# A change to a kernel

A Trainium2 kernel in raw Bass. Each change is traced through the code before it is run; then its result is given, and at the end why.

## The inputs

From the reference program:

~~~python
kernel_name = 'mk_conv_attn_hybrid_d2_conv_nchw256_r4_d4c63b'
~~~

The reference program's inputs, by name, type and shape:

~~~text
x: float32 [4, 64, 16, 16]
L0_conv_proj1_w: float32 [64, 64]
L0_conv_proj1_b: float32 [64]
L0_conv_conv0_w: float32 [64, 1, 5, 5]
L0_conv_conv0_b: float32 [64]
L0_conv_inproj_w: float32 [64, 64]
L0_conv_inproj_b: float32 [64]
L0_conv_dw_w: float32 [64, 1, 3, 3]
L0_conv_dw_b: float32 [64]
L0_conv_ln_g: float32 [64]
L0_conv_ln_b: float32 [64]
L0_conv_off_w: float32 [64, 144]
L0_conv_off_b: float32 [144]
L0_conv_mask_w: float32 [64, 72]
L0_conv_mask_b: float32 [72]
L0_conv_outproj_w: float32 [64, 64]
L0_conv_outproj_b: float32 [64]
L0_conv_conv_w: float32 [64, 64]
L0_conv_conv_b: float32 [64]
L0_conv_proj2_w: float32 [64, 64]
L0_conv_proj2_b: float32 [64]
L1_attn_att_w: float32 [192]
L1_attn_z_w: float32 [64, 128]
L1_attn_z_b: float32 [64]
L1_attn_r_w: float32 [64, 128]
L1_attn_r_b: float32 [64]
L1_attn_f_w: float32 [64, 128]
L1_attn_f_b: float32 [64]
L1_ffn_router_w: float32 [8, 64]
L1_ffn_w1: float32 [8, 64, 64]
L1_ffn_b1: float32 [8, 64]
L1_ffn_w2: float32 [8, 64, 64]
L1_ffn_b2: float32 [8, 64]
~~~

## The kernel

This version passes the check below. Parts that the changes do not touch are left out, as marked.

~~~python
from contextlib import ExitStack
import concourse.bass as bass
from concourse import mybir
ALU = mybir.AluOpType
ACT = mybir.ActivationFunctionType
AX_X = mybir.AxisListType.X
F32 = mybir.dt.float32
BF16 = mybir.dt.bfloat16
I32 = mybir.dt.int32
P = 128
B, C, H, W = 4, 64, 16, 16
BL = 2
BH = B // BL
HW = H * W
# ... lines 15 to 17 left out
NPT = K3 * K3
XL = 4
XQ = W // XL
XG = XL * G
VW = XL * C
OM = 3 * G * NPT
E = 8
EP = E // 2
K5 = 5
# ... lines 27 to 34 stand in the diff
QB = 4
PARTS = 3
# ... lines 37 to 45 stand in the diff
    ("base", 2 * NPT * XL), ("grid", W),
]
COL = {}
_at = 0
for _name, _width in FIELDS:
# ... lines 51 to 53 left out
CUTS = [0, COL["ident2"][0], COL["inproj"][0], COL["outproj_t"][0], COL["w1"][0], NCOL]
def conv_attn_moe(nc, A_x, A_w, v_dram, out):
    ctx = ExitStack()
    with ctx:
        def sb(name, shape, dt=F32):
            return ctx.enter_context(nc.sbuf_tensor(name, shape, dt))
        def sem(name):
            return ctx.enter_context(nc.semaphore(name))
        wts = sb("wts", [P, NCOL])
        def w(name, a=0, b=None, p0=0, p1=P):
            at, width = COL[name]
            return wts[p0:p1, at + a:at + (width if b is None else b)]
# ... lines 66 to 72 stand in the diff
        w_oc = sb("w_oc", [P, P])
        b_oc = sb("b_oc", [P, 1])
        w2c = sb("w2c", [P, P])
# ... lines 76 to 83 stand in the diff
        h_dense = sb("h_dense", [P, BL, HW])
        acc3 = sb("acc3", [P, BL, HW])
        sq = sb("sq", [P, BL, HW])
        lnv = sb("lnv", [P, BL, HW])
# ... lines 88 to 90 left out
        v_tok = sb("v_tok", [P, BL, VW])
        v_win = sb("v_win", [P, BL, K5, VWX * C])
        lg = sb("lg", [P, BL, NPT, XG])
        lmax = sb("lmax", [P, BL, XG])
        lsub = sb("lsub", [P, BL, NPT, XG])
        prob = sb("prob", [P, BL, NPT * XG])
# ... lines 97 to 108 left out
        N5, N3 = 25 - PE5 - DVE5, 9 - PE3 - DVE3
        scaled5 = tap_room[:, :, 0:N5 * HW].rearrange("p b (k n) -> p b k n", k=N5)
        scaled3 = tap_room[:, :, N5 * HW:(N5 + N3) * HW].rearrange("p b (k n) -> p b k n", k=N3)
        part5 = tap_room[:, :, (N5 + N3) * HW:(N5 + N3 + 1) * HW]
        part3 = tap_room[:, :, (N5 + N3 + 1) * HW:(N5 + N3 + 2) * HW]
# ... lines 114 to 116 left out
        xb = sb("xb", [P, BL, HW])
# ... lines 118 to 154 left out
        sq2 = late(HW)
# ... lines 156 to 171 left out
        NT = IT * BH
# ... lines 173 to 178 left out
        p1 = sb("p1", [P, BL, NT, E])
        rest = sb("rest", [P, BL, NT, E])
# ... lines 181 to 190 left out
        comb = sb("comb", [P, BL, NT, E])
        crest = sb("crest", [P, BL, NT, E])
        cparts = sb("cparts", [P, BL, NT, PARTS, E], BF16)
        comb_t = sb("comb_t", [PARTS * E, BL, BH * HW], BF16)
        ps = ctx.enter_context(nc.psum_tensor("ps", [P, BL * QB, 512], F32))
        def bank(bl, i):
            return ps[:, bl * QB + i, :]
# ... lines 198 to 202 left out
        idle_set = sem("idle_set")
        diag5_set = sem("diag5_set")
        cen3_set = sem("cen3_set")
        cenh_set = sem("cenh_set")
# ... lines 207 to 212 stand in the diff
        scaled3_done = sem("scaled3_done")
        xb_ready = sem("xb_ready")
        conv5_done = sem("conv5_done")
        h_ready = sem("h_ready")
        h_copied = sem("h_copied")
        combos_done = sem("combos_done")
        combos_copied = sem("combos_copied")
        d1_done = sem("d1_done")
        v_done = sem("v_done")
        v_copied = sem("v_copied")
        sq1_done = sem("sq1_done")
        var1_done = sem("var1_done")
        ln1_done = sem("ln1_done")
        rstd1_done = sem("rstd1_done")
        xn_done = sem("xn_done")
        x1_done = sem("x1_done")
        off_done = sem("off_done")
# ... lines 230 to 236 stand in the diff
        psum_done = sem("psum_done")
        rsum_done = sem("rsum_done")
        ym_done = sem("ym_done")
        terms_done = sem("terms_done")
# ... lines 241 to 257 left out
        sq2_done = sem("sq2_done")
        var2_done = sem("var2_done")
# ... lines 260 to 304 left out
        res_done = sem("res_done")
        out_stored = sem("out_stored")
        w_loaded = [sem(f"w_loaded{i}") for i in range(len(CUTS) - 1)]
        acc5_step = [sem(f"acc5_step{bl}") for bl in range(BL)]
# ... lines 309 to 314 stand in the diff
        slow_loaded = [sem(f"slow_loaded{bl}") for bl in range(BL)]
        def grid(ap):
            return ap.rearrange("p (y x) -> p y x", y=H)
        def tokens(tile, bl, bh, xl):
            p0, p1_ = half(bh)
            return tile[p0:p1_, bl, xl:HW:XL]
# ... lines 321 to 324 left out
        def msk_ps(bl):
            return om_ps(bl)[:, :, 2 * NPT * G:OM].rearrange("p x (q g) -> p q x g", g=G)
        def points(ap):
            return ap.rearrange("p (q x g) -> p q x g", x=XL, g=G)
# ... lines 329 to 334 left out
        def _(sp):
            sp.dma_start(x_in[:, :, :], A_x).then_inc(x_loaded, 16)
            for i in (1, 3):
                sp.dma_start(wts[:, CUTS[i]:CUTS[i + 1]], A_w[:, CUTS[i]:CUTS[i + 1]]).then_inc(w_loaded[i], 16)
# ... lines 339 to 342 left out
            for bl in range(BL):
                sp.wait_ge(v_copied, bl + 1)
                for bh in range(BH):
                    p0, p1_ = half(bh)
                    inside = v_dram[BL * bh + bl, 2:2 + H, 2:2 + W, :].rearrange("y (q x) c -> y q (x c)", q=XQ)
                    sp.dma_start(inside, v_tok[p0:p1_, bl, :]).then_inc(v_stored[bl], 16)
                sp.wait_ge(v_stored[bl], 16 * BH)
                for dy in range(K5):
                    for bh in range(BH):
                        p0, p1_ = half(bh)
                        rows = bass.AP(v_dram.tensor, v_dram[BL * bh + bl, dy].offset,
                                       [[VP * C, H], [VW, XQ], [1, VWX * C]])
                        sp.dma_start(v_win[p0:p1_, bl, dy, :], rows).then_inc(v_windowed[bl], 16)
# ... lines 356 to 360 left out
        def _(pool):
            g = nc.gpsimd
            g.memset(upad[:, :, :, :], 0.0).then_inc(pads_zero, 1)
            g.memset(ones[:, :], 1.0).then_inc(ones_set, 1)
            g.memset(hpad[:, :, :, :], 0.0).then_inc(pads_zero, 1)
            g.memset(zeros[:, :], 0.0).then_inc(zeros_set, 1)
            pool.wait_ge(w_loaded[0], 16)
            pool.wait_ge(w_loaded[1], 16)
            g.tensor_tensor(cen3[:, :, :], w("center").unsqueeze(1).broadcast_to([P, PE3, P]),
                            w("w3", 0, PE3).unsqueeze(2).broadcast_to([P, PE3, P]), ALU.mult).then_inc(cen3_set, 1)
            for i, name in enumerate(("b_r", "b_f")):
                g.tensor_scalar(half_rf[:, i:i + 1], w(name), 0.5, None, ALU.mult).then_inc(half_set, 1)
            def add_scaled(scaled, count, part, step, ready):
                for k in range(1, count):
                    for bl in range(BL):
                        pool.wait_ge(ready, BL * k + bl + 1)
                        if k > 1:
                            pool.wait_ge(step[bl], k - 1)
                        g.tensor_tensor(part[:, bl, :], scaled[:, bl, 0, :] if k == 1 else part[:, bl, :],
                                        scaled[:, bl, k, :], ALU.add).then_inc(step[bl], 1)
            add_scaled(scaled5, N5, part5, part5_step, scaled5_done)
            add_scaled(scaled3, N3, part3, part3_step, scaled3_done)
            g.tensor_scalar(cenh[:, :], w("center"), 0.5, None, ALU.mult).then_inc(cenh_set, 1)
# ... lines 384 to 397 stand in the diff
                g.tensor_tensor(terms[:, bl, K3 - 1, :, :], ym[:, bl, :, :],
                                hat[:, bl, K3 - 1, 0, :].unsqueeze(1).broadcast_to([P, K3, NPT * XG]),
                                ALU.mult).then_inc(side_terms_done, 1)
            def merge(bl):
                for dy in range(MERGED[bl]):
                    pool.wait_ge(prod_done, K5 * bl + dy + 1)
                    into = prod[:, bl, dy, 0:2, :]
                    g.tensor_tensor(into, into, prod[:, bl, dy, 3:5, :], ALU.add).then_inc(merge_done, 1)
            for bl in range(BL):
                side_terms(bl)
            for bl in range(BL):
# ... lines 409 to 411 left out
                with pool.If(is_far > 0):
# ... lines 413 to 434 left out
                    with pool.Fori(0, H) as y:
                        for bh in range(BH):
                            p0, p1_ = half(bh)
                            row = v_dram[BL * bh + bl].rearrange("y x c -> y (x c)")[bass.ds(y + 2, 1),
                                                                                      2 * C:(2 + W) * C]
                            pool.dma_start(s_v[p0:p1_, :], row.broadcast_to([64, W * C])).then_inc(slow_loaded[bl], 16)
# ... lines 441 to 466 left out
            for bl in range(BL):
                pool.wait_ge(x2_done, bl + 1)
                pool.wait_ge(t2_done, bl + 1)
                g.tensor_tensor(base_out[:, bl, :], t2[:, bl, :], x2[:, bl, :], ALU.add).then_inc(base_done, 1)
        @block.scalar
        def _(act):
            a = nc.scalar
            LN_EXP = "natural_log_exp_and_others"
            act.dma_start(wts[:, CUTS[0]:CUTS[1]], A_w[:, CUTS[0]:CUTS[1]]).then_inc(w_loaded[0], 16)
            for i in (2, 4):
                act.dma_start(wts[:, CUTS[i]:CUTS[i + 1]], A_w[:, CUTS[i]:CUTS[i + 1]]).then_inc(w_loaded[i], 16)
            a.preload_act_table(ACT.Gelu)
            act.wait_ge(w_loaded[0], 16)
            act.wait_ge(pads_zero, 1)
            for bl in range(BL):
                act.wait_ge(proj1_done, bl + 1)
                a.activation(upad[:, bl, 2:2 + H, 2:2 + W], grid(bank(bl, 0)[:, 0:HW]), ACT.Gelu,
                             bias=w("b_proj1")).then_inc(u_ready, 1)
            a.preload_act_table_set(LN_EXP)
            def scale_taps(first, count, side, padded, weights, scaled, done):
                for k in range(count):
                    y0, x0 = (first + k) // side, (first + k) % side
                    for bl in range(BL):
                        a.activation(grid(scaled[:, bl, k, :]), padded[:, bl, y0:y0 + H, x0:x0 + W], ACT.Copy,
# ... lines 491 to 505 stand in the diff
            def inverse_std(bl, log, dst, ready, between, done):
                act.wait_ge(ready, bl + 1)
                at = HW if between is ln1_done else 0
                a.activation(log[:, bl, :], bank(bl, 1)[:, at:at + HW], ACT.Ln, bias=w("eps")).then_inc(between, 1)
# ... lines 510 to 518 stand in the diff
            a.preload_act_table(ACT.Gelu)
            for bl in range(BL):
                act.wait_ge(xn_done, bl + 1)
# ... lines 522 to 527 stand in the diff
                             ACT.Copy).then_inc(lg_copied, 1)
# ... lines 529 to 542 stand in the diff
                             bias=w("minus_one"), accum_out=over_sum[:, bl:bl + 1]).then_inc(over_done, 1)
            def samples(bl):
                act.wait_ge(sT_done, bl + 1)
                a.activation(samp_t[:, bl, :].rearrange("p (q x) -> p x q", x=XL),
                             bank(bl, 0)[:, 0:HW].rearrange("p (x q) -> p x q", x=XL), ACT.Copy).then_inc(sT_copied, 1)
            def copy_tokens(bl):
                act.wait_ge(xtok_done, bl + 1)
                both_it = bank(bl, 2).rearrange("p (t c) -> p t c", t=IT)
                a.activation(a_col[:, bl, :, :], both_it[:, :, P:P + BH], ACT.Copy).then_inc(acol_copied, 1)
                a.activation(xh_tok[:, bl, :, :], both_it[:, :, 0:P], ACT.Copy).then_inc(xtok_copied, 1)
            def softmax_exp(bl):
                act.wait_ge(nbias_done, bl + 1)
                for bh in range(BH):
                    for it in range(IT):
                        a.activation(pr[:, bl, bh * IT + it, :], bank(bl, bh)[:, it * HW:(it + 1) * HW], ACT.Exp,
                                     bias=nbias[:, bl, it, bh:bh + 1],
                                     accum_out=prsum[:, bl, it, bh:bh + 1]).then_inc(exp_done, 1)
            def copy_turned(bl):
                act.wait_ge(pT_done, 2 * bl + 1)
                a.activation(prT[:, bl, 0, :], bank(bl, 3), ACT.Copy).then_inc(pT_copied_act, 1)
            def copy_att(bl):
                act.wait_ge(att_done, bl + 1)
                a.activation(att[:, bl, :], bank(bl, 0)[:, 0:HW], ACT.Copy).then_inc(att_copied, 1)
            def gates(bl):
                act.wait_ge(gates_done, 3 * bl + 1)
                a.activation(rt[:, bl, :], bank(bl, 1)[:, 0:HW], ACT.Tanh, bias=half_rf[:, 0:1],
                             scale=0.5).then_inc(r_done, 1)
                act.wait_ge(gates_done, 3 * bl + 2)
                a.activation(zt[:, bl, :], bank(bl, 2)[:, 0:HW], ACT.Tanh, bias=w("b_z")).then_inc(z_done, 1)
                act.wait_ge(gates_done, 3 * bl + 3)
                a.activation(ft[:, bl, :], bank(bl, 3)[:, 0:HW], ACT.Tanh, bias=half_rf[:, 1:2],
                             scale=0.5).then_inc(f_done, 1)
# ... lines 575 to 601 left out
            for bl in range(BL):
                act.wait_ge(rsub_done, bl + 1)
                a.activation(rexp[:, bl, :, :], rsub[:, bl, :, :], ACT.Exp).then_inc(rexp_done, 1)
            a.preload_act_table(ACT.Gelu)
            for ep in range(EP):
                for bl in range(BL):
                    act.wait_ge(hid_done, ep * BL + bl + 1)
                    a.activation(h_act[:, bl, ep, :].rearrange("p (b n) -> p b n", b=BH),
                                 ps[:, bl * QB:bl * QB + BH, 0:HW], ACT.Gelu,
                                 bias=w("b1", ep, ep + 1)).then_inc(gelu_done, 1)
        @block.vector
        def _(dve):
            v = nc.vector
            v.memset(idle[:, :], 0.0).then_inc(idle_set, 1)
            dve.wait_ge(w_loaded[0], 16)
            v.tensor_tensor(diag5[:, :, :], w("ident").unsqueeze(1).broadcast_to([P, PE5, P]),
                            w("w5", 0, PE5).unsqueeze(2).broadcast_to([P, PE5, P]), ALU.mult).then_inc(diag5_set, 1)
            def taps(first, count, side, acc, padded, weights, bias, step, ready):
                for k in range(first, first + count):
                    for bl in range(BL):
                        src = padded[:, bl, k // side:k // side + H, k % side:k % side + W]
                        to = grid(acc[:, bl, :])
                        if k == first:
                            dve.wait_ge(ready, bl + 1)
                            v.tensor_scalar(to, src, w(weights, k, k + 1), w(bias), ALU.mult,
                                            ALU.add).then_inc(step[bl], 1)
                        else:
# ... lines 629 to 634 stand in the diff
                dve.wait_ge(conv5_done, bl + 1)
                dve.wait_ge(acc5_step[bl], DVE5)
# ... lines 637 to 645 stand in the diff
                                ALU.max).then_inc(lmax_done, 1)
                dve.wait_ge(lmax_done, bl + 1)
                v.tensor_tensor(lsub[:, bl, :, :], lg[:, bl, :, :],
                                lmax[:, bl, :].unsqueeze(1).broadcast_to([P, NPT, XG]),
                                ALU.subtract).then_inc(lsub_done, 1)
# ... lines 651 to 659 stand in the diff
                                prob[:, bl, :].unsqueeze(1).broadcast_to([P, K3, NPT * XG]),
                                ALU.mult).then_inc(ym_done, 1)
                dve.wait_ge(ym_done, bl + 1)
                for jx in range(K3 - 1):
                    v.tensor_tensor(terms[:, bl, jx, :, :], ym[:, bl, :, :],
                                    hat[:, bl, jx, 0, :].unsqueeze(1).broadcast_to([P, K3, NPT * XG]),
                                    ALU.mult).then_inc(terms_done, 1)
            def inverse_sum(bl):
                v.tensor_reduce(psum_p[:, bl, :], prob[:, bl, :].rearrange("p (q x) -> p x q", q=NPT), AX_X,
                                ALU.add).then_inc(psum_done, 1)
                dve.wait_ge(psum_done, bl + 1)
                v.reciprocal(rsum[:, bl, :], psum_p[:, bl, :]).then_inc(rsum_done, 1)
            def products(bl, dy):
# ... lines 673 to 675 left out
                row = v_win[:, bl, dy, 0:VW]
                win = bass.AP(row.tensor, row.offset, [list(row.ap[0]), [C, K5], [GC, XG], [1, GC]])
                v.tensor_tensor(prod[:, bl, dy, :, :].rearrange("p d (x c) -> p d x c", c=GC), win,
                                a5_rows(bl, dy, dy + 1)[:, 0].unsqueeze(3).broadcast_to([P, K5, XG, GC]),
                                ALU.mult).then_inc(prod_done, 1)
# ... lines 681 to 683 left out
            def normalise(bl):
                dve.wait_ge(sum_done, bl + 1)
                dve.wait_ge(rsum_done, bl + 1)
                v.tensor_tensor(samp[:, bl, :].rearrange("p (x c) -> p x c", c=GC),
                                bank(bl, 2)[:, 0:VW].rearrange("p (x c) -> p x c", c=GC),
                                rsum[:, bl, :].unsqueeze(2).broadcast_to([P, XG, GC]), ALU.mult).then_inc(samp_done, 1)
            def gate_u(bl):
                dve.wait_ge(attn0_done, bl + 1)
                dve.wait_ge(u_ready, bl + 1)
                dve.wait_ge(combos_copied, 1)
                v.scalar_tensor_tensor(out=grid(zu[:, bl, :]), in0=grid(bank(bl, 2)[:, 0:HW]), scalar=b_oc[:, 0:1],
                                       in1=upad[:, bl, 2:2 + H, 2:2 + W], op0=ALU.add,
                                       op1=ALU.mult).then_inc(zu_done, 1)
            def copy_t0(bl):
                dve.wait_ge(t0_done, bl + 1)
                dve.wait_ge(xb_ready, 1)
                v.tensor_tensor(t0[:, bl, :], bank(bl, 0)[:, 0:HW], xb[:, bl, :], ALU.add).then_inc(t0_copied, 1)
            def normed2(bl):
                dve.wait_ge(rstd2_done, bl + 1)
                v.tensor_tensor(xh[:, bl, :], bank(bl, 3)[:, 0:HW], rstd2[:, bl, :], ALU.mult).then_inc(xh_done, 1)
                dve.wait_ge(xh_done, bl + 1)
                v.tensor_scalar(q[:, bl, :], xh[:, bl, :], w("wc"), w("wb"), ALU.mult, ALU.add).then_inc(q_done, 1)
            def score_max(bl):
# ... lines 707 to 712 left out
                v.tensor_tensor(a_max[:, bl, :, :], smax[:, bl, :, :], a_col[:, bl, :, :],
                                ALU.add).then_inc(amax_done, 1)
                dve.wait_ge(amax_done, bl + 1)
                v.tensor_tensor(nbias[:, bl, :, :], a_col[:, bl, :, :], a_max[:, bl, :, :],
                                ALU.subtract).then_inc(nbias_done, 1)
            def t0_xh(bl):
                dve.wait_ge(t0_copied, bl + 1)
                dve.wait_ge(xh_done, bl + 1)
                v.scalar_tensor_tensor(out=t0h[:, bl, :], in0=xh[:, bl, :], scalar=0.5, in1=t0[:, bl, :], op0=ALU.mult,
                                       op1=ALU.add).then_inc(t0h_done, 1)
            def inverse_rows(bl):
                for bh in range(BH):
# ... lines 725 to 727 left out
                    for it in range(IT):
                        v.tensor_scalar(norm[:, bl, bh * IT + it, :], w("ident"), prinv[:, bl, it, bh:bh + 1], None,
                                        ALU.mult).then_inc(norm_done, 1)
# ... lines 731 to 733 left out
            def gated(bl):
                dve.wait_ge(r_done, bl + 1)
                v.scalar_tensor_tensor(out=rx_[:, bl, :], in0=rt[:, bl, :], scalar=0.5, in1=xh[:, bl, :], op0=ALU.mult,
                                       op1=ALU.mult).then_inc(rx_done, 1)
                dve.wait_ge(rx_done, bl + 1)
                dve.wait_ge(t0h_done, bl + 1)
                v.tensor_tensor(gsum[:, bl, :], rx_[:, bl, :], t0h[:, bl, :], ALU.add).then_inc(gsum_done, 1)
                dve.wait_ge(z_done, bl + 1)
                dve.wait_ge(f_done, bl + 1)
                v.scalar_tensor_tensor(out=fz_[:, bl, :], in0=ft[:, bl, :], scalar=1.0, in1=zt[:, bl, :], op0=ALU.add,
                                       op1=ALU.mult).then_inc(fz_done, 1)
                dve.wait_ge(fz_done, bl + 1)
                dve.wait_ge(gsum_done, bl + 1)
                v.scalar_tensor_tensor(out=t2[:, bl, :], in0=fz_[:, bl, :], scalar=0.5, in1=gsum[:, bl, :],
                                       op0=ALU.mult, op1=ALU.add).then_inc(t2_done, 1)
            def normed3(bl):
                dve.wait_ge(rstd3_done, bl + 1)
                v.tensor_tensor(x2[:, bl, :], bank(bl, 0)[:, 0:HW], rstd3[:, bl, :], ALU.mult).then_inc(x2_done, 1)
# ... lines 752 to 758 left out
            inverse_sum(0)
            products(0, 2)
            flags(1)
            products(0, 3)
# ... lines 763 to 774 stand in the diff
            normed2(0)
            copy_t0(1)
            normed2(1)
            for bl in range(BL):
# ... lines 779 to 803 left out
            for bl in range(BL):
                dve.wait_ge(route_step[bl], 1)
                v.tensor_tensor(rsub[:, bl, :, :], logits(bl), over_e(rmax, bl), ALU.subtract).then_inc(rsub_done, 1)
# ... lines 807 to 830 left out
            for bl in range(BL):
                dve.wait_ge(route_step[bl], steps[0])
                v.tensor_tensor(cparts[:, bl, :, 2, :], crest[:, bl, :, :], cparts[:, bl, :, 1, :],
                                ALU.subtract).then_inc(comb_done, 1)
            for bl in range(BL):
                dve.wait_ge(combT_done, bl + 1)
                v.tensor_copy(comb_t[:, bl, :],
                              bank(bl, 2).bitcast(BF16)[0:PARTS * E, 0:BH * HW]).then_inc(combT_copied, 1)
            for ep in range(EP):
                for bl in range(BL):
# ... lines 841 to 845 left out
                    v.tensor_tensor(h_cmb[:, bl, ep % 2, :], h_act[:, bl, ep, :], bank(bl, 2),
                                    ALU.mult).then_inc(hcmb_done, 1)
            for bl in range(BL):
                dve.wait_ge(y_done, (EP - 1) * BL + bl + 1)
                dve.wait_ge(base_done, bl + 1)
                v.tensor_tensor(res[:, bl, :], bank(bl, 3)[:, 0:HW], base_out[:, bl, :], ALU.add).then_inc(res_done, 1)
        @block.tensor
        def _(pe):
            def mm(out_, lhsT, rhs, start=True, stop=True):
                return nc.tensor.matmul(out_, lhsT, rhs, start=start, stop=stop, skip_group_check=True)
            def keep_warm(n, into):
                for _ in range(n):
                    mm(into, idle[:, 0:P], idle[:, :])
# ... lines 859 to 861 left out
            pe.wait_ge(w_loaded[0], 16)
            for bl in range(BL):
                mm(bank(bl, 0)[:, 0:HW], w("proj1"), x_in[:, bl, :]).then_inc(proj1_done, 1)
            keep_warm(WARM[1], bank(1, 3))
            pe.wait_ge(diag5_set, 1)
            for bl in range(BL):
                pe.wait_ge(u_ready, bl + 1)
                for k in range(PE5):
                    last = mm(grid(bank(bl, 1)[:, 0:HW]), diag5[:, k, :],
                              upad[:, bl, k // 5:k // 5 + H, k % 5:k % 5 + W], k == 0, False)
            for bl in range(BL):
                pe.wait_ge(part5_step[bl], N5 - 1)
                mm(bank(bl, 1)[:, 0:HW], w("ident"), part5[:, bl, :], False, True).then_inc(conv5_done, 1)
            pe.wait_ge(w_loaded[1], 16)
            pe.wait_ge(w_loaded[3], 16)
            mm(bank(0, 3)[:, 0:P], w("outproj_t"), w("conv"))
            mm(bank(0, 3)[:, P:P + 1], w("conv"), w("b_outproj"))
            mm(bank(0, 3)[:, 2 * P:3 * P], w("proj2_t"), w("center")).then_inc(combos_done, 1)
            pe.wait_ge(cen3_set, 1)
            for bl in range(BL):
                pe.wait_ge(h_ready, bl + 1)
# ... lines 883 to 914 stand in the diff
                    for bh in range(BH):
                        p0, p1_ = half(bh)
                        last = mm(om_ps(bl)[p0:p1_, xl, 0:OM], tokens(x1, bl, bh, xl), w("offmask", p0=p0, p1=p1_),
                                  False, True)
                last.then_inc(off_done, 1)
            def window_weights(bl):
                pe.wait_ge(v_copied, bl + 1)
                pe.wait_ge(xn_done, bl + 1)
                for jx in range(K3):
# ... lines 924 to 927 left out
                    for jy in range(K3):
                        term = terms[:, bl, jx, jy, :].rearrange("p (i j c) -> p j i c", i=K3, j=K3)
                        cut = AR - jy
                        last = mm(a5_rows(bl, jy, AR)[:, :, jx:jx + K3, :], w("ident"), term[:, 0:cut],
# ... lines 932 to 936 left out
            def flags(bl):
                pe.wait_ge(over_done, bl + 1)
                pe.wait_ge(hats_done, 2 * bl + 2)
                mm(bank(bl, 2)[0:1, 0:1], over_sum[:, bl:bl + 1], w("one")).then_inc(over_total, 1)
# ... lines 941 to 952 left out
            def to_channels(bl):
                pe.wait_ge(samp_done, bl + 1)
                pe.wait_ge(slow_done, bl + 1)
                for xl in range(XL):
                    for bh in range(BH):
                        p0, p1_ = half(bh)
                        last = mm(bank(bl, 0)[p0:p1_, xl * 64:xl * 64 + 64], samp[p0:p1_, bl, xl * C:(xl + 1) * C],
                                  w("ident2", p0=p0, p1=p1_))
                last.then_inc(sT_done, 1)
            def shortcut(bl):
                pe.wait_ge(xb_ready, 1)
                mm(bank(bl, 3)[:, 0:HW], w("center"), xb[:, bl, :], True, False)
            def project(bl):
                pe.wait_ge(sT_copied, bl + 1)
                mm(bank(bl, 2)[:, 0:HW], w_oc[:, :], samp_t[:, bl, :]).then_inc(attn0_done, 1)
            def close_l0(bl):
                pe.wait_ge(zu_done, bl + 1)
                mm(bank(bl, 3)[:, 0:HW], w2c[:, :], zu[:, bl, :], False, True)
                mm(bank(bl, 0)[:, 0:HW], w("proj2"), zu[:, bl, :]).then_inc(t0_done, 1)
            def variance(bl, tile, ready, done):
                pe.wait_ge(ready, bl + 1)
                mm(bank(bl, 1)[:, 0:HW], w("mean"), tile[:, bl, :]).then_inc(done, 1)
            def scores(bl, it):
# ... lines 976 to 978 left out
                for m in range(2):
                    for bh in range(BH):
                        p0, p1_ = half(bh)
# ... lines 982 to 1006 left out
            def attend(bl):
                pe.wait_ge(pT_copied_act, bl + 1)
                pe.wait_ge(pT_copied_dve, bl + 1)
                for jt in range(IT):
                    for bh in range(BH):
                        p0, p1_ = half(bh)
                        last = mm(bank(bl, 0)[p0:p1_, 0:HW], xh_tok[:, bl, jt, p0:p1_],
# ... lines 1014 to 1019 left out
                for i, name in enumerate(("ra", "za", "fa")):
                    mm(bank(bl, 1 + i)[:, 0:HW], w(name), att[:, bl, :], False, True).then_inc(gates_done, 1)
            def centre3(bl):
                pe.wait_ge(cenh_set, 1)
                pe.wait_ge(gsum_done, bl + 1)
# ... lines 1025 to 1030 stand in the diff
            flags(1)
            for bl in range(BL):
                shortcut(bl)
            window_weights(1)
# ... lines 1035 to 1049 stand in the diff
            scores(0, 0)
            variance(1, sq2, sq2_done, var2_done)
            scores(0, 1)
            token_major(0)
# ... lines 1054 to 1056 left out
            keep_warm(WARM[5], bank(0, 3))
# ... lines 1058 to 1072 left out
            def hidden(ep, bl):
                if ep:
                    pe.wait_ge(gelu_done, (ep - 1) * BL + bl + 1)
                for bh in range(BH):
                    at = (ep * BH + bh) * P
                    last = mm(bank(bl, bh)[:, 0:HW], w("w1", at, at + P), x2[:, bl, :])
                last.then_inc(hid_done, 1)
            def turn_comb(bl):
# ... lines 1081 to 1083 left out
                for bh in range(BH):
                    for it in range(IT):
                        c0 = bh * HW + it * P
                        last = nc.tensor.transpose(
                            turned[0:PARTS * E, c0:c0 + P],
                            cparts[:, bl, it * BH + bh, :, :].rearrange("p a e -> p (a e)"), ident_b[:, :])
                last.then_inc(combT_done, 1)
# ... lines 1091 to 1101 stand in the diff
                mm(bank(bl, 2), pick_b[:, ep * P:(ep + 1) * P], comb_t[:, bl, :]).then_inc(spread_done, 1)
# ... lines 1103 to 1122 stand in the diff
                                  h_cmb[:, bl, ep % 2, bh * HW:(bh + 1) * HW], False, ep == EP - 1)
                    last.then_inc(y_done, 1)
def _packed(i):
    import numpy as np
    def both(a):
        return np.concatenate([a, a], 0)
    def diag(a):
        out = np.zeros((P, P), np.float32)
        out[:C, :C] = a
        out[C:, C:] = a
        return out
    def sides(a):
        out = np.zeros((2, C, 2, a.shape[1]), np.float32)
# ... lines 1136 to 1138 left out
    def top(a):
        out = np.zeros((P, a.shape[1]), np.float32)
        out[:a.shape[0]] = a
        return out
    g = {k: np.asarray(a) for k, a in i.items()}
    L0, L1, FF = "L0_conv_", "L1_attn_", "L1_ffn_"
    f = {}
    f["proj1"] = diag(g[L0 + "proj1_w"])
    f["w5"] = both(g[L0 + "conv0_w"].reshape(C, 25))
    f["w3"] = both(g[L0 + "dw_w"].reshape(C, 9))
    for name, key in (("b_proj1", "proj1_b"), ("b_conv0", "conv0_b"), ("b_dw", "dw_b"), ("g_ln", "ln_g"),
                      ("b_ln", "ln_b"), ("b_proj2", "proj2_b"), ("b_outproj", "outproj_b"), ("b_conv", "conv_b")):
        f[name] = both(g[L0 + key][:, None])
    f["eps"] = np.full((P, 1), 1e-5, np.float32)
    f["one"] = np.ones((P, 1), np.float32)
    f["minus_one"] = -np.ones((P, 1), np.float32)
    for n, name in ((1, "wb"), (2, "wc")):
        f[name] = both(g[L1 + "att_w"][n * C:(n + 1) * C, None])
    f["wa"] = sides(g[L1 + "att_w"][:C, None])
    for gate in "zrf":
# ... lines 1159 to 1177 stand in the diff
    f["proj2_t"] = diag(g[L0 + "proj2_w"].T)
    w1 = np.zeros((BH, C, EP, BH, 2, C), np.float32)
    for bh in range(BH):
        w1[bh, :, :, bh] = g[FF + "w1"].reshape(EP, 2, C, C).transpose(2, 0, 1, 3)
    f["w1"] = w1.reshape(P, -1)
    f["w2"] = g[FF + "w2"].reshape(EP, P, C).transpose(1, 0, 2).reshape(P, EP * C)
    f["router"] = sides(g[FF + "router_w"].T)
    f["b2"] = top(np.tile(g[FF + "b2"], (PARTS, 1)))
    pick = np.zeros((P, EP, 2, C), np.float32)
    for e in range(E):
        pick[e:PARTS * E:E, e // 2, e % 2] = 1.0
    f["pick"] = pick.reshape(P, EP * P)
    p = np.arange(P)
    base = np.zeros((P, 2, K3, K3, XL), np.float32)
    base[:, 0] = ((p % XQ) * XL)[:, None, None, None] + np.arange(XL) + (np.arange(K3) - 1)[:, None, None]
    base[:, 1] = ((p // XQ) % H)[:, None, None, None] + (np.arange(K3) - 1)[None, :, None]
    f["rank"] = np.tile(E - np.arange(E, dtype=np.float32), (P, 1))
    f["base"] = base.reshape(P, -1)
    f["grid"] = np.tile(np.arange(W, dtype=np.float32), (P, 1))
# ... lines 1197 to 1199 left out
def kernel(**inputs):
# ... lines 1201 to 1211 left out
    v_dram = nc.dram_tensor("v_padded", (B, VP, VP, C), F32, kind="Internal").ap()
# ... lines 1213 to 1217 left out
~~~

## The check

Each version is built for the chip and then run in the instruction-level simulator with its race detector on. The run must end, and the outputs must be finite and agree with the reference within bounds. A version can fail by a data race, a semaphore race, a deadlock, NaN or inf, wrong values, a read of memory that it has not written, or a refusal by the build. The simulator fills memory that was never written with NaN and refuses most reads of bytes that still belong to an earlier tile.

## Change 1, to the kernel above

~~~diff
--- before.py
+++ after.py
@@ -27,8 +27,8 @@
 UP, HP = W + 4, W + 2
 VP = W + 4
 VWX = XL + 4
-PE5, DVE5 = 10, 10
-PE3, DVE3 = 3, 3
+PE5, DVE5 = 9, 11
+PE3, DVE3 = 3, 4
 AR = 3
 MERGED = 5, 4
 WARM = 8, 4, 5, 6, 2, 6
@@ -37,9 +37,9 @@
 FIELDS = [
     ("proj1", P), ("w5", 25), ("w3", 9), ("b_proj1", 1), ("b_conv0", 1), ("b_dw", 1), ("g_ln", 1), ("b_ln", 1),
     ("eps", 1), ("one", 1), ("minus_one", 1), ("b_proj2", 1), ("b_outproj", 1), ("b_conv", 1), ("wb", 1), ("wc", 1),
-    ("b_z", 1), ("b_r", 1), ("b_f", 1), ("b1", EP), ("ident", P), ("wa", BH),
+    ("b_z", 1), ("b_r", 1), ("b_f", 1), ("b1", EP), ("later", 2), ("later_b2", 2), ("ident", P), ("wa", BH),
     ("ident2", C), ("center", P), ("mean", P),
-    ("inproj", C), ("b_inproj", C), ("offmask", OM), ("b_offmask", OM),
+    ("inproj", C), ("offmask", OM), ("b_row", C + OM),
     ("outproj_t", P), ("conv", P), ("proj2", P), ("proj2_t", P),
     ("zx", P), ("za", P), ("rx", P), ("ra", P), ("fx", P), ("fa", P),
     ("w1", EP * BH * P), ("w2", EP * C), ("router", BH * E), ("b2", C), ("pick", EP * P), ("rank", E),
@@ -66,7 +66,7 @@
         def half(bh):
             return bh * 64, bh * 64 + 64
         x_in = sb("x_in", [P, BL, HW])
-        ones = sb("ones", [P, P])
+        ones = sb("ones", [PARTS, P], BF16)
         idle = sb("idle", [P, 512], BF16)
         cen3 = sb("cen3", [P, PE3, P])
         cenh = sb("cenh", [P, P])
@@ -76,8 +76,12 @@
         half_rf = sb("half_rf", [P, 2])
         pick_b = sb("pick_b", [PARTS * E, EP * P], BF16)
         ident_b = sb("ident_b", [P, P], BF16)
-        b2_parts = sb("b2_parts", [PARTS * E, PARTS, C], BF16)
+        b_row = sb("b_row", [PARTS, C + OM], BF16)
+        b_row_rest = sb("b_row_rest", [PARTS, 2, C + OM])
+        b_row_part = sb("b_row_part", [PARTS, 2, C + OM], BF16)
+        b2_row = sb("b2_row", [PARTS * E, C], BF16)
         b2_rest = sb("b2_rest", [PARTS * E, 2, C])
+        b2_part = sb("b2_part", [PARTS * E, 2, C], BF16)
         upad = sb("upad", [P, BL, UP, UP])
         acc5 = sb("acc5", [P, BL, HW])
         hpad = sb("hpad", [P, BL, HP, HP])
@@ -207,6 +211,7 @@
         half_set = sem("half_set")
         pick_set = sem("pick_set")
         b2_step = sem("b2_step")
+        b_row_step = sem("b_row_step")
         proj1_done = sem("proj1_done")
         u_ready = sem("u_ready")
         scaled5_done = sem("scaled5_done")
@@ -230,7 +235,6 @@
         lg_copied = sem("lg_copied")
         abs_done = sem("abs_done")
         hats_done = sem("hats_done")
-        near_hat = sem("near_hat")
         lmax_done = sem("lmax_done")
         lsub_done = sem("lsub_done")
         prob_done = sem("prob_done")
@@ -309,6 +313,7 @@
         acc3_step = [sem(f"acc3_step{bl}") for bl in range(BL)]
         part5_step = [sem(f"part5_step{bl}") for bl in range(BL)]
         part3_step = [sem(f"part3_step{bl}") for bl in range(BL)]
+        near_hat = [sem(f"near_hat{bl}") for bl in range(BL)]
         route_step = [sem(f"route_step{bl}") for bl in range(BL)]
         v_stored = [sem(f"v_stored{bl}") for bl in range(BL)]
         v_windowed = [sem(f"v_windowed{bl}") for bl in range(BL)]
@@ -384,14 +389,6 @@
             pool.wait_ge(w_loaded[4], 16)
             g.tensor_copy(pick_b[:, :], w("pick", p1=PARTS * E)).then_inc(pick_set, 1)
             g.tensor_copy(ident_b[:, :], w("ident")).then_inc(pick_set, 1)
-            left = w("b2", p1=PARTS * E)
-            for i in range(PARTS):
-                g.tensor_copy(b2_parts[:, i, :], left).then_inc(b2_step, 1)
-                if i < PARTS - 1:
-                    pool.wait_ge(b2_step, 2 * i + 1)
-                    g.tensor_tensor(b2_rest[:, i, :], left, b2_parts[:, i, :], ALU.subtract).then_inc(b2_step, 1)
-                    pool.wait_ge(b2_step, 2 * i + 2)
-                    left = b2_rest[:, i, :]
             def side_terms(bl):
                 pool.wait_ge(ym_done, bl + 1)
                 pool.wait_ge(hats_done, 2 * bl + 2)
@@ -491,15 +488,14 @@
                                      scale=w(weights, first + k, first + k + 1)).then_inc(done, 1)
             act.wait_ge(u_ready, BL)
             scale_taps(PE5 + DVE5, N5, 5, upad, "w5", scaled5, scaled5_done)
+            act.wait_ge(h_ready, BL)
+            scale_taps(PE3 + DVE3, N3, 3, hpad, "w3", scaled3, scaled3_done)
+            for bl in range(BL):
+                a.activation(grid(h_dense[:, bl, :]), hpad[:, bl, 1:1 + H, 1:1 + W], ACT.Copy).then_inc(h_copied, 1)
             act.wait_ge(combos_done, 1)
             a.activation(w_oc[:, :], bank(0, 3)[:, 0:P], ACT.Copy)
             a.activation(b_oc[:, :], bank(0, 3)[:, P:P + 1], ACT.Identity, bias=w("b_conv"))
             a.activation(w2c[:, :], bank(0, 3)[:, 2 * P:3 * P], ACT.Copy).then_inc(combos_copied, 1)
-            for bl in range(BL):
-                act.wait_ge(h_ready, bl + 1)
-                a.activation(grid(h_dense[:, bl, :]), hpad[:, bl, 1:1 + H, 1:1 + W], ACT.Copy).then_inc(h_copied, 1)
-            scale_taps(PE3 + DVE3, N3, 3, hpad, "w3", scaled3, scaled3_done)
-            a.activation(xb[:, :, :], x_in[:, :, :], ACT.Identity, bias=w("b_proj2")).then_inc(xb_ready, 1)
             def square(bl, src, dst, ready, done):
                 act.wait_ge(ready, bl + 1)
                 a.activation(dst[:, bl, :], src, ACT.Square).then_inc(done, 1)
@@ -510,9 +506,6 @@
                 act.wait_ge(between, bl + 1)
                 a.activation(dst[:, bl, :], log[:, bl, :], ACT.Exp, scale=-0.5).then_inc(done, 1)
             for bl in range(BL):
-                act.wait_ge(v_done, bl + 1)
-                a.activation(v_tok[:, bl, :], bank(bl, 0)[:, 0:VW], ACT.Copy).then_inc(v_copied, 1)
-            for bl in range(BL):
                 square(bl, bank(bl, 1)[:, 0:HW], sq, d1_done, sq1_done)
             for bl in range(BL):
                 inverse_std(bl, lnv, rstd, var1_done, ln1_done, rstd1_done)
@@ -522,6 +515,10 @@
                 a.activation(x1[:, bl, :], xn[:, bl, :], ACT.Gelu, bias=w("b_ln"),
                              scale=w("g_ln")).then_inc(x1_done, 1)
             a.preload_act_table_set(LN_EXP)
+            for bl in range(BL):
+                act.wait_ge(v_done, bl + 1)
+                a.activation(v_tok[:, bl, :], bank(bl, 0)[:, 0:VW], ACT.Copy).then_inc(v_copied, 1)
+            a.activation(xb[:, :, :], x_in[:, :, :], ACT.Identity, bias=w("b_proj2")).then_inc(xb_ready, 1)
             def hats(bl):
                 act.wait_ge(off_done, bl + 1)
                 a.activation(lg[:, bl, :, :].rearrange("p q (x g) -> p q x g", g=G), msk_ps(bl),
@@ -529,14 +526,14 @@
                 a.activation(points(o_abs[:, bl, :]), off_ps(bl), ACT.Abs).then_inc(abs_done, 1)
                 hat_x = [points(hat[:, bl, k, :, :].rearrange("p c n -> p (c n)")) for k in range(K3)]
                 a.activation(hat_x[2], off_ps(bl), ACT.Relu).then_inc(hats_done, 1)
-                act.wait_ge(lsub_done, bl + 1)
-                a.activation(prob[:, bl, :], lsub[:, bl, :, :].rearrange("p q x -> p (q x)"),
-                             ACT.Exp).then_inc(prob_done, 1)
                 a.activation(hat_x[0], off_ps(bl), ACT.Relu, scale=-1.0).then_inc(hats_done, 1)
                 if bl:
                     act.wait_ge(abs_done, bl + 1)
                     a.activation(hat[:, bl, 1, :, :].rearrange("p c n -> p (c n)"), o_abs[:, bl, :], ACT.Identity,
-                                 bias=w("one"), scale=-1.0).then_inc(near_hat, 1)
+                                 bias=w("one"), scale=-1.0).then_inc(near_hat[bl], 1)
+                act.wait_ge(lsub_done, bl + 1)
+                a.activation(prob[:, bl, :], lsub[:, bl, :, :].rearrange("p q x -> p (q x)"),
+                             ACT.Exp).then_inc(prob_done, 1)
             def over(bl):
                 act.wait_ge(abs_done, bl + 1)
                 a.activation(s_pos[:, bl, :, :].rearrange("p c n -> p (c n)"), o_abs[:, bl, :], ACT.Relu,
@@ -629,6 +626,18 @@
                             dve.wait_ge(step[bl], k - first)
                             v.scalar_tensor_tensor(out=to, in0=src, scalar=w(weights, k, k + 1), in1=to,
                                                    op0=ALU.mult, op1=ALU.add).then_inc(step[bl], 1)
+            def into_parts(src, n, rest, part, out_, later, step):
+                left = src
+                for i in range(PARTS - 1):
+                    if i:
+                        dve.wait_ge(step, 2 * i)
+                    v.tensor_copy(part[:, i, :], left).then_inc(step, 1)
+                    dve.wait_ge(step, 2 * i + 1)
+                    v.scalar_tensor_tensor(out=rest[:, i, :], in0=part[:, i, :], scalar=w(later, i, i + 1, 0, n),
+                                           in1=left, op0=ALU.mult, op1=ALU.add).then_inc(step, 1)
+                    left = rest[:, i, :]
+                dve.wait_ge(step, 2 * PARTS - 2)
+                v.tensor_copy(out_[:, :], left).then_inc(step, 1)
             taps(PE5, DVE5, 5, acc5, upad, "w5", "b_conv0", acc5_step, u_ready)
             dve.wait_ge(pads_zero, 2)
             for bl in range(BL):
@@ -637,9 +646,13 @@
                 v.tensor_tensor(hpad[:, bl, 1:1 + H, 1:1 + W], grid(bank(bl, 1)[:, 0:HW]), grid(acc5[:, bl, :]),
                                 ALU.add).then_inc(h_ready, 1)
             taps(PE3, DVE3, 3, acc3, hpad, "w3", "b_dw", acc3_step, h_ready)
+            dve.wait_ge(w_loaded[2], 16)
+            into_parts(w("b_row", p1=PARTS), PARTS, b_row_rest, b_row_part, b_row, "later", b_row_step)
             for bl in range(BL):
                 dve.wait_ge(rstd1_done, bl + 1)
                 v.tensor_tensor(xn[:, bl, :], bank(bl, 1)[:, 0:HW], rstd[:, bl, :], ALU.mult).then_inc(xn_done, 1)
+            dve.wait_ge(w_loaded[4], 16)
+            into_parts(w("b2", p1=PARTS * E), PARTS * E, b2_rest, b2_part, b2_row, "later_b2", b2_step)
             def softmax(bl):
                 dve.wait_ge(lg_copied, bl + 1)
                 v.tensor_reduce(lmax[:, bl, :], lg[:, bl, :, :].rearrange("p q x -> p x q"), AX_X,
@@ -651,9 +664,9 @@
                 if bl == 0:
                     dve.wait_ge(abs_done, bl + 1)
                     v.tensor_scalar(hat[:, bl, 1, :, :].rearrange("p c n -> p (c n)"), o_abs[:, bl, :], -1.0, 1.0,
-                                    ALU.mult, ALU.add).then_inc(near_hat, 1)
+                                    ALU.mult, ALU.add).then_inc(near_hat[bl], 1)
             def window_terms(bl):
-                dve.wait_ge(near_hat, bl + 1)
+                dve.wait_ge(near_hat[bl], 1)
                 dve.wait_ge(hats_done, 2 * bl + 2)
                 dve.wait_ge(prob_done, bl + 1)
                 v.tensor_tensor(ym[:, bl, :, :], hat[:, bl, :, 1, :],
@@ -763,12 +776,12 @@
             products(0, 4)
             products(1, 0)
             inverse_sum(1)
+            normalise(0)
             products(1, 1)
             products(1, 2)
-            normalise(0)
+            gate_u(0)
             products(1, 3)
             products(1, 4)
-            gate_u(0)
             copy_t0(0)
             normalise(1)
             gate_u(1)
@@ -883,32 +896,32 @@
                 for k in range(PE3):
                     mm(grid(bank(bl, 1)[:, 0:HW]), cen3[:, k, :],
                        hpad[:, bl, k // 3:k // 3 + H, k % 3:k % 3 + W], k == 0, False)
+            for bl in range(BL):
+                pe.wait_ge(part3_step[bl], N3 - 1)
+                mm(bank(bl, 1)[:, 0:HW], w("center"), part3[:, bl, :], False, False)
+                pe.wait_ge(acc3_step[bl], DVE3)
+                mm(bank(bl, 1)[:, 0:HW], w("center"), acc3[:, bl, :], False, True).then_inc(d1_done, 1)
+            for bl in range(BL):
+                pe.wait_ge(sq1_done, bl + 1)
+                mm(bank(bl, 1)[:, HW:2 * HW], w("mean"), sq[:, bl, :]).then_inc(var1_done, 1)
+            keep_warm(WARM[2], bank(1, 0))
             pe.wait_ge(w_loaded[2], 16)
             pe.wait_ge(ones_set, 1)
+            pe.wait_ge(b_row_step, 2 * PARTS - 1)
+            pe.wait_ge(combos_copied, 1)
             for bl in range(BL):
                 pe.wait_ge(h_copied, bl + 1)
                 mm(bank(bl, 0)[:, 0:VW].rearrange("p (x c) -> p x c", c=C), ones[:, :],
-                   w("b_inproj").unsqueeze(1).broadcast_to([P, XL, C]), True, False)
+                   b_row[:, 0:C].unsqueeze(1).broadcast_to([PARTS, XL, C]), True, False)
                 for xl in range(XL):
                     for bh in range(BH):
                         p0, p1_ = half(bh)
                         last = mm(bank(bl, 0)[p0:p1_, xl * C:(xl + 1) * C], tokens(h_dense, bl, bh, xl),
                                   w("inproj", p0=p0, p1=p1_), False, True)
                 last.then_inc(v_done, 1)
-            for bl in range(BL):
-                pe.wait_ge(part3_step[bl], N3 - 1)
-                mm(bank(bl, 1)[:, 0:HW], w("center"), part3[:, bl, :], False, False)
-                pe.wait_ge(acc3_step[bl], DVE3)
-                mm(bank(bl, 1)[:, 0:HW], w("center"), acc3[:, bl, :], False, True).then_inc(d1_done, 1)
-            pe.wait_ge(combos_copied, 1)
-            for bl in range(BL):
                 for i in range(2):
                     mm(om_ps(bl)[:, 2 * i:2 * i + 2, 0:OM], ones[:, :],
-                       w("b_offmask").unsqueeze(1).broadcast_to([P, 2, OM]), True, False)
-                pe.wait_ge(sq1_done, bl + 1)
-                mm(bank(bl, 1)[:, HW:2 * HW], w("mean"), sq[:, bl, :]).then_inc(var1_done, 1)
-            pe.wait_ge(v_copied, BL)
-            keep_warm(WARM[2], bank(1, 0))
+                       b_row[:, C:C + OM].unsqueeze(1).broadcast_to([PARTS, 2, OM]), True, False)
             for bl in range(BL):
                 pe.wait_ge(x1_done, bl + 1)
                 for xl in range(XL):
@@ -1025,6 +1038,7 @@
                 mm(bank(bl, 0)[:, 0:HW], w("center"), gsum[:, bl, :], True, False)
                 pe.wait_ge(fz_done, bl + 1)
                 mm(bank(bl, 0)[:, 0:HW], cenh[:, :], fz_[:, bl, :], False, True).then_inc(d3_done, 1)
+            pe.wait_ge(v_copied, BL)
             keep_warm(WARM[3], bank(1, 0))
             window_weights(0)
             flags(0)
@@ -1035,15 +1049,15 @@
             for dy in range(K5):
                 window_sum(0, dy)
             window_sum(1, 0)
+            to_channels(0)
             window_sum(1, 1)
-            to_channels(0)
+            project(0)
             window_sum(1, 2)
-            project(0)
             window_sum(1, 3)
+            close_l0(0)
             window_sum(1, 4)
-            close_l0(0)
+            variance(0, sq2, sq2_done, var2_done)
             to_channels(1)
-            variance(0, sq2, sq2_done, var2_done)
             project(1)
             keep_warm(WARM[4], bank(1, 1))
             close_l0(1)
@@ -1091,11 +1105,9 @@
             def bias2(bl):
                 pe.wait_ge(b2_step, 2 * PARTS - 1)
                 pe.wait_ge(combT_copied, bl + 1)
-                for i in range(PARTS):
-                    for bh in range(BH):
-                        p0, p1_ = half(bh)
-                        mm(bank(bl, 3)[p0:p1_, 0:HW], b2_parts[:, i, :], comb_t[:, bl, bh * HW:(bh + 1) * HW],
-                           i == 0, False)
+                for bh in range(BH):
+                    p0, p1_ = half(bh)
+                    mm(bank(bl, 3)[p0:p1_, 0:HW], b2_row[:, :], comb_t[:, bl, bh * HW:(bh + 1) * HW], True, False)
             def spread(ep, bl):
                 if ep:
                     pe.wait_ge(hcmb_done, (ep - 1) * BL + bl + 1)
@@ -1103,20 +1115,22 @@
             for bl in range(BL):
                 route(bl)
                 hidden(0, bl)
-            for ep in range(1, EP - 1):
-                for bl in range(BL):
-                    hidden(ep, bl)
+            for bl in range(BL):
+                hidden(1, bl)
             for bl in range(BL):
                 turn_comb(bl)
-            for bl in range(BL):
-                hidden(EP - 1, bl)
+            hidden(2, 0)
+            for bl in range(BL):
                 bias2(bl)
                 spread(0, bl)
+            hidden(2, 1)
             for ep in range(EP):
                 for bl in range(BL):
                     pe.wait_ge(hcmb_done, ep * BL + bl + 1)
                     if ep + 1 < EP:
                         spread(ep + 1, bl)
+                    if ep == 0:
+                        hidden(EP - 1, bl)
                     for bh in range(BH):
                         p0, p1_ = half(bh)
                         last = mm(bank(bl, 3)[p0:p1_, 0:HW], w("w2", ep * C, (ep + 1) * C),
@@ -1159,19 +1173,22 @@
         f["b_" + gate] = both(g[L1 + gate + "_b"][:, None])
         f[gate + "x"] = diag(g[L1 + gate + "_w"][:, :C].T)
         f[gate + "a"] = diag(g[L1 + gate + "_w"][:, C:].T)
+    rows = np.arange(P)[:, None]
+    f["later"] = -(rows > np.arange(2)).astype(np.float32)
+    f["later_b2"] = -(rows // E > np.arange(2)).astype(np.float32)
     f["b1"] = g[FF + "b1"].reshape(EP, P).T
     f["ident"] = np.eye(P, dtype=np.float32)
     f["ident2"] = both(np.eye(C, dtype=np.float32))
     f["center"] = diag((np.eye(C) - 1.0 / C).astype(np.float32))
     f["mean"] = diag(np.full((C, C), 1.0 / C, np.float32))
     f["inproj"] = both(g[L0 + "inproj_w"])
-    f["b_inproj"] = top(g[L0 + "inproj_b"][None])
     def order(off, mask):
         off = off.reshape(-1, G, NPT, 2).transpose(0, 3, 2, 1).reshape(-1, 2 * NPT * G)
         mask = mask.reshape(-1, G, NPT).transpose(0, 2, 1).reshape(-1, NPT * G)
         return np.concatenate([off, mask], 1)
     f["offmask"] = both(order(g[L0 + "off_w"], g[L0 + "mask_w"]))
-    f["b_offmask"] = top(order(g[L0 + "off_b"][None], g[L0 + "mask_b"][None]))
+    b_row = np.concatenate([g[L0 + "inproj_b"][None], order(g[L0 + "off_b"][None], g[L0 + "mask_b"][None])], 1)
+    f["b_row"] = top(np.tile(b_row, (PARTS, 1)))
     f["outproj_t"] = diag(g[L0 + "outproj_w"].T)
     f["conv"] = diag(g[L0 + "conv_w"])
     f["proj2"] = diag(g[L0 + "proj2_w"])
~~~

### Trace

1. Hunks in order.
   - Tap splits become PE5/DVE5 = 9/11 and PE3/DVE3 = 3/4.
   - FIELDS gains `later`, `later_b2` and `b_row`, and loses two bias fields.
   - `ones` becomes bf16 [3,128].
   - New b_row and b2 tiles appear, with `b_row_step`. `near_hat` becomes one semaphore per bl.
   - Pool loses the b2 split.
   - ACT moves the 3x3 scaling, `h_dense`, combos, `v_tok` and `xb`, and reorders `hats`.
   - DVE gains `into_parts` and moves `normalise(0)` and `gate_u(0)`.
   - PE moves the in-projection and om bias, reorders the window phase and the FFN phase, and reduces `bias2` to one matmul per half.
   - The host packing follows.

2. Tap counts. N5 = 25-9-11 = 5 and N3 = 9-3-4 = 2. PE takes 5x5 taps 0..8, DVE 9..19, ACT 20..24. For 3x3, PE takes 0..2, DVE 3..6, ACT 7..8. Each tap is covered once. Pool with N3 = 2 runs only k = 1, waits `scaled3_done` for 3 (bl 0) or 4 (bl 1), and adds slots 0 and 1. The step reaches 1, which is what `pe.wait_ge(part3_step[bl], N3 - 1)` asks. `acc3_step` reaches 4 = DVE3. For 5x5, part5 reaches 4 = N5-1 and acc5 reaches 11. The counts close.

3. `into_parts` semaphores. The copy gives 1, wait 1; the STT gives 2, wait 2; the copy gives 3, wait 3; the STT gives 4, wait 4; the final copy gives 5. PE waits 2*3-1 = 5. The Trainium skill, on VectorE, says DRAIN does not make a same-engine read-after-write safe; each such read here has a wait. `later` lies before `ident2`, so `w_loaded[0]` covers it, and DVE waited on that first. `b_row` lies in cut 2 and `b2` in cut 4, both waited on just above their calls. All operands start at partition 0.

4. Values. `later` is -(row > i). For i = 0, row 0 keeps the source and rows 1 and 2 subtract bf16(source). For i = 1, only row 2 subtracts again. The final bf16 copy gives row a = part a. With ones as weights, K = 3 sums the three parts, so the in-projection and om bias stay near fp32. `ones` and `b_row` are both bf16. `b_row[:, 0:C]` broadcast to [3,4,64] fits the 256 output columns, and C:C+OM matches the host concatenation.

5. Does `bias2` still compute comb times b2? `comb_t` row a*8+e holds comb part a, as `"p a e -> p (a e)"` shows. `b2_row` row a*8+e holds b2 part a, since `later_b2` uses rows // E. The matmul gives c0*b0 + c1*b1 + c2*b2 and drops cross terms such as c1*b0. The old loop multiplied every b2 part by all rows and kept them. The loss is at most about 2^-8 + 2^-8 relative, roughly 0.8% of the b2 term alone, and usually less. For a bias of a few hundredths that is at most a few 1e-4 in an output that also holds x2 and t2. It comes after routing, so no expert choice can flip. This is a real precision loss whose size against the check depends on b2 and on bounds not shown.

6. `near_hat`. ACT now does the bl 1 hat before `lsub_done`, so it could precede DVE's bl 0 increment. With one shared counter that would be ambiguous; `dve.wait_ge(near_hat[bl], 1)` on separate semaphores, each with one writer, removes it. `hats_done` still reaches 2*bl+2 after `hat_x[0]`, the last om read, so `flags(bl)` writing bank(bl,2) is held. The exp of `prob` keeps its own wait.

7. Early phase waits.
   - ACT waits `h_ready` 2, which DVE gives after conv5; conv5 needs scaled5 through Pool, which ACT issues before that wait.
   - PE issues combos without waiting for ACT, then cen3, part3 and acc3. None needs combos_copied.
   - `b_row_step` comes from DVE after its 3x3 taps and before `rstd1_done`, so PE's wait meets no cycle. var1 is issued before that wait.
   - ACT's squares, inverse_std and x1 precede `v_tok`. None needs v_done, and PE does not need `v_copied` before off. No cycle.

8. Banks in that phase. `keep_warm(WARM[2], bank(1, 0))` now precedes the in-projection. The earlier reader of bank(1,0) was Gelu, finished at `u_ready` 2, which PE waited for. The in-projection result is next threatened by WARM[3] on bank(1,0) and by window weights; `pe.wait_ge(v_copied, BL)` stands immediately before the first. bank(0,3) holds combos until `combos_copied`, waited for before the om bias. var1's start clears bits in bank(bl,1) only after d1's group is done and `sq1_done` has come. The om_ps layout is in left-out lines.

9. `xb` moves after `v_tok`; its readers `shortcut` and `copy_t0` wait `xb_ready`. `h_dense` is waited through `h_copied`.

10. Window phase. `normalise(0)` needs sum_done 1, from window_sum(0,4), which is before window_sum(1,0) on PE and of the products needs only those of bl 0. `to_channels(0)` follows window_sum(1,0), whose product is issued before `normalise(0)`. `gate_u(0)` follows products(1,2), while project(0) needs window_sum(1,1). `close_l0(0)` follows window_sum(1,3), whose products(1,3) comes before `copy_t0(0)`. These are ordered without a cycle.

11. `variance(0, sq2, ...)` now precedes `to_channels(1)`. Would ACT run `samples(1)` before the square of bl 0? If so, ACT would wait for sT_done 2 while PE waits for sq2_done 1. The ACT call order is in left-out lines, so it is not judged. DVE issues `copy_t0(0)` before `normalise(1)`, consistent with bl 0's square coming first.

12. FFN. hid_done runs (0,0),(0,1),(1,0),(1,1),(2,0),(2,1),(3,0),(3,1), matching ACT's ep-major Gelu waits. hidden(2,0) waits gelu 3, hidden(2,1) waits 4. At ep 0, hidden(3,0) waits gelu 5, hidden(3,1) waits 6, both already fed. hcmb 1 needs spread(0,0) and Gelu(0,0), both issued before. `h_act` has a slot per ep. `bias2` starts each half in its own quadrants, and by the Trainium skill's PSUM page zero regions are per bank and quadrant, so the second start does not clear the first half. Later w2 matmuls accumulate.

13. Removing the Pool b2 block drops only `b2_step` waits; its `w_loaded[4]` wait stays. Space grows by about 3.6 KiB per partition, as G is 8 (`L0_conv_mask_w` is [64, 72]); no total can be formed. `ones` has no other printed use.

14. Weighing: no printed line shows a race or cycle. The riskiest items are the dropped cross terms in `bias2`, small beside the output, and the unseen ACT order against variance(0). The riskiest new overwrite, WARM[3] into bank(1,0), is closed by `pe.wait_ge(v_copied, BL)`. A pass is expected, with wrong values as the likeliest alternative.

Verdict before the run: it passes the check (chance of passing: 80 in 100).

### Result

The version passed the check.

## Why change 1 passed

A near version failed with a semaphore race:

~~~text
SemaphoreRace: Activation (I-453) increments semaphore 136:near_hat from 1 to 2 and is not ordered after DVE (I-652)'s wait for it >= 1, which can be met by DVE (I-649) (incremented it to 1) and also by this update: on hardware the wait may pass after either.
~~~

From that version to this one:

~~~diff
--- before.py
+++ after.py
@@ -236,5 +236,4 @@
         abs_done = sem("abs_done")
         hats_done = sem("hats_done")
-        near_hat = sem("near_hat")
         lmax_done = sem("lmax_done")
         lsub_done = sem("lsub_done")
@@ -315,4 +314,5 @@
         part5_step = [sem(f"part5_step{bl}") for bl in range(BL)]
         part3_step = [sem(f"part3_step{bl}") for bl in range(BL)]
+        near_hat = [sem(f"near_hat{bl}") for bl in range(BL)]
         route_step = [sem(f"route_step{bl}") for bl in range(BL)]
         v_stored = [sem(f"v_stored{bl}") for bl in range(BL)]
@@ -531,5 +531,5 @@
                     act.wait_ge(abs_done, bl + 1)
                     a.activation(hat[:, bl, 1, :, :].rearrange("p c n -> p (c n)"), o_abs[:, bl, :], ACT.Identity,
-                                 bias=w("one"), scale=-1.0).then_inc(near_hat, 1)
+                                 bias=w("one"), scale=-1.0).then_inc(near_hat[bl], 1)
                 act.wait_ge(lsub_done, bl + 1)
                 a.activation(prob[:, bl, :], lsub[:, bl, :, :].rearrange("p q x -> p (q x)"),
@@ -665,7 +665,7 @@
                     dve.wait_ge(abs_done, bl + 1)
                     v.tensor_scalar(hat[:, bl, 1, :, :].rearrange("p c n -> p (c n)"), o_abs[:, bl, :], -1.0, 1.0,
-                                    ALU.mult, ALU.add).then_inc(near_hat, 1)
+                                    ALU.mult, ALU.add).then_inc(near_hat[bl], 1)
             def window_terms(bl):
-                dve.wait_ge(near_hat, bl + 1)
+                dve.wait_ge(near_hat[bl], 1)
                 dve.wait_ge(hats_done, 2 * bl + 2)
                 dve.wait_ge(prob_done, bl + 1)
~~~

The weakest place is the bl 1 near hat. In `hats`, this change moves the ACT write of `hat[:, bl, 1, :, :]` and its increment ahead of `act.wait_ge(lsub_done, bl + 1)`. DVE still writes the bl 0 near hat and increments for it. Nothing printed then orders ACT's bl 1 increment after DVE's wait for bl 0 or after DVE's bl 0 increment.

The near version had these orders with one `near_hat`. Its message shows this: DVE I-649 raises the semaphore to 1, DVE I-652 waits for at least 1, and Activation I-453 raises it from 1 to 2 without being ordered after that wait. I-652 is likely `dve.wait_ge(near_hat, bl + 1)` for bl 0. If ACT came first, the wait could pass before the bl 0 hat was written.

This version has `near_hat = [sem(f"near_hat{bl}") for bl in range(BL)]` and `dve.wait_ge(near_hat[bl], 1)`. Each semaphore has one increment and one writer, so only the right one meets the wait.

In the earlier passing kernel the ACT increment stood after `act.wait_ge(lsub_done, bl + 1)`. That likely ordered it, but the DVE call order is left out.

On a chip. No chip run of this version is shown, and a pass in the simulator leaves that open.

The trace in hindsight. Step 6 decided it: it saw the moved increment, called a shared counter ambiguous and closed it with the per-bl semaphores. Step 14 nevertheless named WARM[3] as the riskiest overwrite, not this.

The result settles step 5's doubt (cross terms stay within bounds) and step 11's (no deadlock from `variance(0, sq2, ...)`), which rested on the left-out ACT order.

To carry over. When a semaphore has increments from two engines and a change moves one increment ahead of a wait, check that for every wait at a lower count it is still ordered after the wait or after the increments that the wait counts, or that each increment has its own semaphore.
